# Filler matmuls in three phases to keep the tensor engine warm, with a reordered first operator square and merged row sums

A Trainium2 kernel in raw Bass, reviewed for correctness before it was run.

## The reference

~~~python
import numpy as np
import jax
import jax.numpy as jnp
def _softmax(x, axis=-1):
    return jax.nn.softmax(x, axis=axis)
def _gelu(x):
    return jax.nn.gelu(x, approximate=True)
def _silu(x):
    return jax.nn.silu(x)
def _sigmoid(x):
    return jax.nn.sigmoid(x)
def _layernorm(x, axis=-1, eps=1e-05):
    m = jnp.mean(x, axis=axis, keepdims=True)
    v = jnp.var(x, axis=axis, keepdims=True)
    return (x - m) / jnp.sqrt(v + eps)
def _scatter_add(tgt, idx, src, axis=0):
    return tgt.at[idx].add(src)
def _segment_sum(src, seg, n):
    return jax.ops.segment_sum(src, seg, n)
kernel_name = 'mk_adj_resnorm_d4_adj_r2_63602a'
def setup_inputs(seed: int=0):
    np.random.seed(seed)
    _w = jnp.asarray
    def _rec_inputs():
        import jax
        import jax.numpy as jnp
        _gk = jax.random.key(seed)
        x = 7.22e-05 + 1 * jax.random.normal(jax.random.fold_in(_gk, 1), (16, 512, 128), jnp.float32)
        _a = jax.random.bernoulli(jax.random.fold_in(_gk, 2), 0.0078125, (512, 512))
        _a = jnp.logical_or(_a, jnp.swapaxes(_a, -1, -2))
        _a = jnp.logical_or(_a, jnp.eye(512, dtype=bool))
        _af = _a.astype(jnp.float32)
        _af = _af * jax.random.uniform(jax.random.fold_in(_gk, 3), (512, 512), jnp.float32, 0.05, 0.000976562)
        adj = _af
        return (x, adj)
    x, adj = _rec_inputs()
    def _L0_gnn_setup():
        import jax, jax.numpy as jnp
        import numpy as np
        N_STEPS = 8
        SPATIAL_SCALE = 1.0
        key = jax.random.key(seed)
        ks = jax.random.split(key, 6)
        B, N, D = (32, 512, 128)
        x = jax.random.normal(ks[0], (B, N, D), dtype=jnp.float32)
        adj_mx = jax.random.uniform(ks[1], (N, N), dtype=jnp.float32) / N
        alpha_train = jnp.ones((N,), dtype=jnp.float32)
        w = jnp.eye(D, dtype=jnp.float32) + 0.01 * jax.random.normal(ks[2], (D, D), dtype=jnp.float32)
        d = jax.random.uniform(ks[3], (D,), dtype=jnp.float32)
        fc_in_w = jax.random.normal(ks[4], (D, D), dtype=jnp.float32) * (1.0 / np.sqrt(D))
        fc_in_b = jnp.zeros((D,), dtype=jnp.float32)
        return {'x': x, 'adj_mx': adj_mx, 'alpha_train': alpha_train, 'w': w, 'd': d, 'fc_in_w': fc_in_w, 'fc_in_b': fc_in_b, 'vt': 0}
    _L0_gnn_all = _L0_gnn_setup()
    _L0_gnn_in = {k: v for k, v in _L0_gnn_all.items() if k in ('alpha_train', 'w', 'd', 'fc_in_w', 'fc_in_b')}
    del _L0_gnn_all
    def _L1_gnn_setup():
        import jax, jax.numpy as jnp
        import numpy as np
        B, T, D, H = (64, 1024, 128, 128)
        MAX_SKIP = 4
        def _lstm_last(Wih, Whh, bih, bhh, xs):
            N, _, Hd = xs.shape
            bias = bih + bhh
            def step(carry, x_t):
                h, c = carry
                g = x_t @ Wih.T + h @ Whh.T + bias
                i, f, gg, o = jnp.split(g, 4, axis=-1)
                c = jax.nn.sigmoid(f) * c + jax.nn.sigmoid(i) * jnp.tanh(gg)
                h = jax.nn.sigmoid(o) * jnp.tanh(c)
                return ((h, c), None)
            init = (jnp.zeros((N, Hd), xs.dtype), jnp.zeros((N, Hd), xs.dtype))
            (h_last, _), _ = jax.lax.scan(step, init, jnp.swapaxes(xs, 0, 1))
            return h_last
        key = jax.random.key(seed)
        ks = jax.random.split(key, 8)
        s = 0.05
        x = jax.random.normal(ks[0], (B, T, D), jnp.float32)
        adj = jax.random.uniform(ks[1], (T, T), jnp.float32) / T
        Wg0 = jax.random.normal(ks[2], (D, H), jnp.float32) * s
        bg0 = jnp.zeros((H,), jnp.float32)
        Wg1 = jax.random.normal(ks[3], (H, H), jnp.float32) * s
        bg1 = jnp.zeros((H,), jnp.float32)
        Wih = jax.random.normal(ks[4], (MAX_SKIP, 4 * H, H), jnp.float32) * s
        Whh = jax.random.normal(ks[5], (MAX_SKIP, 4 * H, H), jnp.float32) * s
        bih = jax.random.normal(ks[6], (MAX_SKIP, 4 * H), jnp.float32) * s
        bhh = jax.random.normal(ks[7], (MAX_SKIP, 4 * H), jnp.float32) * s
        return dict(x=x, adj=adj, Wg0=Wg0, bg0=bg0, Wg1=Wg1, bg1=bg1, Wih=Wih, Whh=Whh, bih=bih, bhh=bhh)
    _L1_gnn_all = _L1_gnn_setup()
    _L1_gnn_in = {k: v for k, v in _L1_gnn_all.items() if k in ('Wg0', 'bg0', 'Wg1', 'bg1', 'Wih', 'Whh', 'bih', 'bhh')}
    del _L1_gnn_all
    def _L2_gnn_setup():
        import jax, jax.numpy as jnp
        import numpy as np
        EPS = 1e-05
        def _batchnorm(x, gamma, beta):
            mu = jnp.mean(x, axis=0)
            var = jnp.var(x, axis=0)
            return (x - mu) * jax.lax.rsqrt(var + EPS) * gamma + beta
        key = jax.random.key(seed)
        ks = jax.random.split(key, 4)
        b, n, d, h, o = (32, 1024, 128, 256, 128)
        features = jax.random.normal(ks[0], (b, n, d), dtype=jnp.float32)
        A = jax.random.uniform(ks[1], (n, n), dtype=jnp.float32)
        lim1 = float(np.sqrt(6.0 / (d + h)))
        W1 = jax.random.uniform(ks[2], (h, d), minval=-lim1, maxval=lim1, dtype=jnp.float32)
        b1 = jnp.zeros((h,), jnp.float32)
        lim2 = float(np.sqrt(6.0 / (h + o)))
        W2 = jax.random.uniform(ks[3], (o, h), minval=-lim2, maxval=lim2, dtype=jnp.float32)
        b2 = jnp.zeros((o,), jnp.float32)
        g1 = jnp.ones((h,), jnp.float32)
        be1 = jnp.zeros((h,), jnp.float32)
        g2 = jnp.ones((o,), jnp.float32)
        be2 = jnp.zeros((o,), jnp.float32)
        return {'features': features, 'A': A, 'W1': W1, 'b1': b1, 'g1': g1, 'be1': be1, 'W2': W2, 'b2': b2, 'g2': g2, 'be2': be2}
    _L2_gnn_all = _L2_gnn_setup()
    _L2_gnn_in = {k: v for k, v in _L2_gnn_all.items() if k in ('W1', 'b1', 'g1', 'be1', 'W2', 'b2', 'g2', 'be2')}
    del _L2_gnn_all
    def _L3_gnn_setup():
        import jax, jax.numpy as jnp
        import numpy as np
        BT, N, D, HEADS, E = (512, 64, 128, 4, 256)
        LRELU_SLOPE = 0.2
        EPS = 1e-08
        key = jax.random.key(seed)
        ks = jax.random.split(key, 8)
        d = D
        return {'H': jax.random.normal(ks[0], (BT, N, d), jnp.float32), 'W_lin': jax.random.normal(ks[1], (d, d), jnp.float32) / np.sqrt(d).astype(np.float32), 'W_val': jax.random.normal(ks[2], (d, d), jnp.float32) / np.sqrt(d).astype(np.float32), 'a': jax.random.normal(ks[3], (HEADS, d // HEADS), jnp.float32), 'W_out': jax.random.normal(ks[4], (d, d), jnp.float32) / np.sqrt(d).astype(np.float32), 'A0': jax.random.uniform(ks[5], (N, N), jnp.float32), 'src': jax.random.randint(ks[6], (E,), 0, N, jnp.int32), 'dst': jax.random.randint(ks[7], (E,), 0, N, jnp.int32)}
    _L3_gnn_all = _L3_gnn_setup()
    _L3_gnn_in = {k: v for k, v in _L3_gnn_all.items() if k in ('W_lin', 'W_val', 'a', 'W_out', 'src', 'dst')}
    del _L3_gnn_all
    return {'x': x, 'adj': adj, 'L0_gnn_alpha_train': _L0_gnn_in['alpha_train'], 'L0_gnn_w': _L0_gnn_in['w'], 'L0_gnn_d': _L0_gnn_in['d'], 'L0_gnn_fc_in_w': _L0_gnn_in['fc_in_w'], 'L0_gnn_fc_in_b': _L0_gnn_in['fc_in_b'], 'L1_gnn_Wg0': _L1_gnn_in['Wg0'], 'L1_gnn_bg0': _L1_gnn_in['bg0'], 'L1_gnn_Wg1': _L1_gnn_in['Wg1'], 'L1_gnn_bg1': _L1_gnn_in['bg1'], 'L1_gnn_Wih': _L1_gnn_in['Wih'], 'L1_gnn_Whh': _L1_gnn_in['Whh'], 'L1_gnn_bih': _L1_gnn_in['bih'], 'L1_gnn_bhh': _L1_gnn_in['bhh'], 'L2_gnn_W1': _L2_gnn_in['W1'], 'L2_gnn_b1': _L2_gnn_in['b1'], 'L2_gnn_g1': _L2_gnn_in['g1'], 'L2_gnn_be1': _L2_gnn_in['be1'], 'L2_gnn_W2': _L2_gnn_in['W2'], 'L2_gnn_b2': _L2_gnn_in['b2'], 'L2_gnn_g2': _L2_gnn_in['g2'], 'L2_gnn_be2': _L2_gnn_in['be2'], 'L3_gnn_W_lin': _L3_gnn_in['W_lin'], 'L3_gnn_W_val': _L3_gnn_in['W_val'], 'L3_gnn_a': _L3_gnn_in['a'], 'L3_gnn_W_out': _L3_gnn_in['W_out'], 'L3_gnn_src': _L3_gnn_in['src'], 'L3_gnn_dst': _L3_gnn_in['dst']}
def reference(x, adj, L0_gnn_alpha_train, L0_gnn_w, L0_gnn_d, L0_gnn_fc_in_w, L0_gnn_fc_in_b, L1_gnn_Wg0, L1_gnn_bg0, L1_gnn_Wg1, L1_gnn_bg1, L1_gnn_Wih, L1_gnn_Whh, L1_gnn_bih, L1_gnn_bhh, L2_gnn_W1, L2_gnn_b1, L2_gnn_g1, L2_gnn_be1, L2_gnn_W2, L2_gnn_b2, L2_gnn_g2, L2_gnn_be2, L3_gnn_W_lin, L3_gnn_W_val, L3_gnn_a, L3_gnn_W_out, L3_gnn_src, L3_gnn_dst):
    import jax
    import jax.numpy as jnp
    def _L0_gnn_ref(x, adj_mx, alpha_train, w, d, fc_in_w, fc_in_b, vt):
        import jax, jax.numpy as jnp
        import numpy as np
        N_STEPS = 8
        SPATIAL_SCALE = 1.0
        x0 = jax.lax.stop_gradient(x)
        h = jnp.einsum('bnd,ed->bne', x, fc_in_w) + fc_in_b
        alph = jax.nn.sigmoid(alpha_train)[:, None]
        d_clamped = jnp.clip(d, 0.0, 1.0)
        w_eff = w * d_clamped @ w.T
        dt = jnp.float32(SPATIAL_SCALE / N_STEPS)
        def euler_step(h, _):
            ax = jnp.einsum('nm,bmd->bnd', adj_mx, h)
            f = alph * 0.5 * (ax - h) + h @ w_eff - h + x0
            return (h + dt * f, None)
        h, _ = jax.lax.scan(euler_step, h, None, length=N_STEPS)
        return h
    def _L1_gnn_ref(x, adj, Wg0, bg0, Wg1, bg1, Wih, Whh, bih, bhh):
        import jax, jax.numpy as jnp
        import numpy as np
        B, T, D, H = (64, 1024, 128, 128)
        MAX_SKIP = 4
        def _lstm_last(Wih, Whh, bih, bhh, xs):
            N, _, Hd = xs.shape
            bias = bih + bhh
            def step(carry, x_t):
                h, c = carry
                g = x_t @ Wih.T + h @ Whh.T + bias
                i, f, gg, o = jnp.split(g, 4, axis=-1)
                c = jax.nn.sigmoid(f) * c + jax.nn.sigmoid(i) * jnp.tanh(gg)
                h = jax.nn.sigmoid(o) * jnp.tanh(c)
                return ((h, c), None)
            init = (jnp.zeros((N, Hd), xs.dtype), jnp.zeros((N, Hd), xs.dtype))
            (h_last, _), _ = jax.lax.scan(step, init, jnp.swapaxes(xs, 0, 1))
            return h_last
        h = jax.nn.relu(jnp.einsum('ts,bsh->bth', adj, x @ Wg0 + bg0))
        h = jax.nn.relu(jnp.einsum('ts,bsh->bth', adj, h @ Wg1 + bg1))
        Bv, Tv, Hd = h.shape
        for p in range(1, MAX_SKIP + 1):
            nw = Tv // p
            wins = h[:, :nw * p, :].reshape(Bv * nw, p, Hd)
            last = _lstm_last(Wih[p - 1], Whh[p - 1], bih[p - 1], bhh[p - 1], wins)
            idx = jnp.arange(nw) * p + (p - 1)
            h = h.at[:, idx, :].set(last.reshape(Bv, nw, Hd))
        return h
    def _L2_gnn_ref(features, A, W1, b1, g1, be1, W2, b2, g2, be2):
        import jax, jax.numpy as jnp
        import numpy as np
        EPS = 1e-05
        def _batchnorm(x, gamma, beta):
            mu = jnp.mean(x, axis=0)
            var = jnp.var(x, axis=0)
            return (x - mu) * jax.lax.rsqrt(var + EPS) * gamma + beta
        b, n, d = features.shape
        A_norm = A + jnp.eye(n, dtype=A.dtype)
        deg = jnp.sum(A_norm, axis=0) + jnp.sum(A_norm, axis=1) - jnp.diagonal(A_norm)
        dinv = jax.lax.rsqrt(deg)
        A_hat = A_norm * dinv[:, None] * dinv[None, :]
        agg = jnp.einsum('nm,bmd->bnd', A_hat, features)
        x = agg.reshape(-1, d)
        h = jax.nn.relu(_batchnorm(x @ W1.T + b1, g1, be1))
        out = h @ W2.T + b2
        out = _batchnorm(out, g2, be2)
        return out.reshape(b, n, -1)
    def _L3_gnn_ref(H, W_lin, W_val, a, W_out, A0, src, dst):
        import jax, jax.numpy as jnp
        import numpy as np
        BT, N, D, HEADS, E = (512, 64, 128, 4, 256)
        LRELU_SLOPE = 0.2
        EPS = 1e-08
        bt, n, d = H.shape
        h, dh = a.shape
        Xq = (H @ W_lin.T).reshape(bt, n, h, dh)
        Xv = (H @ W_val.T).reshape(bt, n, h, dh)
        Qs = Xq[:, src]
        Kt = Xq[:, dst]
        e = jnp.einsum('behd,hd->beh', jax.nn.leaky_relu(Qs + Kt, LRELU_SLOPE), a)
        e = e + jnp.log(A0[src, dst] + EPS)[None, :, None]
        e_t = e.transpose(1, 0, 2)
        m = jax.ops.segment_max(e_t, src, num_segments=n)
        ex = jnp.exp(e_t - m[src])
        denom = jax.ops.segment_sum(ex, src, num_segments=n)
        attn = ex / denom[src]
        Vt = Xv[:, dst].transpose(1, 0, 2, 3)
        Y = jax.ops.segment_sum(attn[..., None] * Vt, src, num_segments=n)
        Y = Y.transpose(1, 0, 2, 3).reshape(bt, n, d)
        return Y @ W_out.T
    x = _layernorm(x + _L0_gnn_ref(x, adj, L0_gnn_alpha_train, L0_gnn_w, L0_gnn_d, L0_gnn_fc_in_w, L0_gnn_fc_in_b, 0), axis=-1)
    x = _layernorm(x + _L1_gnn_ref(x, adj, L1_gnn_Wg0, L1_gnn_bg0, L1_gnn_Wg1, L1_gnn_bg1, L1_gnn_Wih, L1_gnn_Whh, L1_gnn_bih, L1_gnn_bhh), axis=-1)
    x = _layernorm(x + _L2_gnn_ref(x, adj, L2_gnn_W1, L2_gnn_b1, L2_gnn_g1, L2_gnn_be1, L2_gnn_W2, L2_gnn_b2, L2_gnn_g2, L2_gnn_be2), axis=-1)
    x = _layernorm(x + _L3_gnn_ref(x, L3_gnn_W_lin, L3_gnn_W_val, L3_gnn_a, L3_gnn_W_out, adj, L3_gnn_src, L3_gnn_dst), axis=-1)
    return x
_drawn_inputs = setup_inputs
def setup_inputs(seed=0):
    import zlib
    import numpy as np
    out = dict(_drawn_inputs(seed))
    spreads = {'L0_gnn_alpha_train': (1.0, 0.6),
     'L0_gnn_fc_in_b': (0.0, 0.376),
     'L1_gnn_bg0': (0.0, 0.8),
     'L1_gnn_bg1': (0.0, 0.8),
     'L2_gnn_b1': (0.0, 0.8),
     'L2_gnn_g1': (1.0, 0.2),
     'L2_gnn_be1': (0.0, 0.1),
     'L2_gnn_b2': (0.0, 0.8),
     'L2_gnn_g2': (1.0, 0.2),
     'L2_gnn_be2': (0.0, 0.1)}
    factors = {'L1_gnn_Wg0': 8.0,
     'L1_gnn_Wg1': 8.0,
     'L1_gnn_Wih': 8.0,
     'L1_gnn_Whh': 8.0,
     'L1_gnn_bhh': 2.689}
    for name, (base, spread) in spreads.items():
        noise = np.random.default_rng([zlib.crc32(name.encode()), seed]).standard_normal(out[name].shape)
        drawn = base * np.exp(spread * noise) if base else spread * noise
        out[name] = jnp.asarray(drawn.astype(out[name].dtype))
    for name, factor in factors.items():
        out[name] = (out[name] * factor).astype(out[name].dtype)
    return out
~~~

## The kernel before

This version passed the check below.

Parts that the change does not touch are left out, as marked.

~~~python
import math
from contextlib import ExitStack
import concourse.bass as bass
from concourse import mybir
ALU = mybir.AluOpType
ACT = mybir.ActivationFunctionType
AX = mybir.AxisListType
F32 = mybir.dt.float32
F32R = mybir.dt.float32r
I32 = mybir.dt.int32
P = 128
EPS = 1e-5
N_STEPS = 8
DT = 1.0 / N_STEPS
BABY = 3
NCO = N_STEPS + 1
MAX_SKIP = 4
QB = 4
LOWEST = -3.0e38
def binom(n, k):
    return float(math.comb(n, k))
class Shared:
# ... lines 23 to 25 left out
        eng.wait_ge(sem, value)
def peeled(eng, n, step):
    step(0, n == 1)
    if n > 2:
        with eng.Fori(1, n - 1) as i:
            step(i, False)
    if n > 1:
        step(n - 1, True)
def peeled_two(eng, n, step):
    step(0, False)
    step(1, False)
    with eng.Fori(2, n - 1) as i:
        step(i, False)
    step(n - 1, True)
def product(pe, out, lhs, rhs, start=True, stop=True):
    pe.matmul(out, lhs[0], rhs[0], start=start, stop=False)
    pe.matmul(out, lhs[0], rhs[1], start=False, stop=False)
    return pe.matmul(out, lhs[1], rhs[0], start=False, stop=stop)
def low_part(eng, out, full, high):
    return eng.tensor_tensor(out, full, high.bitcast(F32), ALU.subtract)
def allocators(nc, ctx):
    def sb(name, shape, dt=F32):
        return ctx.enter_context(nc.sbuf_tensor(name, shape, dt))
    def sem(name):
        return ctx.enter_context(nc.semaphore(name))
    return sb, sem
def phase_operators(nc, sh, d):
    C, D, N = sh.C, sh.D, sh.N
    with ExitStack() as ctx:
        sb, sem = allocators(nc, ctx)
        w_nat = sb("w_nat", [P, D])
        wT = sb("wT", [P, D])
        wTd = sb("wTd", [P, D])
        fcw = sb("fcw", [P, D])
        dcol = sb("dcol", [P, 1])
        dclip = sb("dclip", [P, 1])
        bcol = sb("bcol", [P, 1])
# ... lines 63 to 66 left out
        L = sb("L", [P, C, N])
        Lh = sb("Lh", [P, C, N], F32R)
        Ll = sb("Ll", [P, C, N], F32R)
        RP = sb("RP", [P, NCO, D])
        Ef = sb("Ef", [P, NCO, D])
        groups = "ABCD"
        NG, W = len(groups), 4
        bsel = sb("bsel", [P, NCO, W])
        V = sb("V", [W, NG, D])
        pair = sb("pair", [P, C, 2])
        turned = sb("turned", [P, C, W])
        U = sb("U", [P, C, W], F32R)
        UT = sb("UT", [W, NG, N])
        NE = sh.NE
        K = NE // P
        R = sh.R
# ... lines 83 to 106 left out
        S = {n: sem(n) for n in names}
# ... lines 108 to 124 left out
        ALL_SET = 3 + len(sh.const_values) + 2
        block = ctx.enter_context(nc.Block())
        @block.sync
        def _(sp):
# ... lines 129 to 135 left out
            for q in range(sh.NB // QB):
# ... lines 137 to 139 left out
                if q == 0:
                    for k, name in enumerate(("src", "dst")):
                        sp.dma_start(ir[:, k, :], d[f"L3_gnn_{name}"].rearrange("(o e) -> o e", o=1)
                                     .broadcast_to([P, NE])).then_inc(S["ir_in"], 16)
            sp.wait_ge(S["dve_tile"], at["PERM"] + 1)
            sp.dma_start(sh.edges, ss[0:1, :, :].rearrange("p j e -> p (j e)")).then_inc(S["ss_done"], 16)
            sp.wait_ge(S["x_in"], 16 * C * (sh.NB // QB))
            sp.wait_ge(S["ss_done"], 16)
        @block.gpsimd
        def _(pool):
            pool.memset(sh.ident[:, :], 0.0).then_inc(S["memsets"], 1)
            pool.wait_ge(S["memsets"], 1)
            pool.affine_select(out=sh.ident[:, :], in_=sh.ident[:, :], compare_op=ALU.not_equal, fill=1.0,
# ... lines 153 to 159 left out
            for c in range(C):
                pool.wait_ge(S["lh_done"], c + 1)
                low_part(pool, Ll[:, c, :], L[:, c, :], Lh[:, c, :]).then_inc(S["ll_done"], 1)
            for k, value in enumerate(sh.const_values):
                pool.memset(sh.const[:, k, :], value).then_inc(S["memsets"], 1)
# ... lines 165 to 171 left out
        def _(act):
# ... lines 173 to 179 left out
            for c in range(C):
                act.wait_ge(S["l_done"], c + 1)
                act.activation(Lh[:, c, :], L[:, c, :], ACT.Copy).then_inc(S["lh_done"], 1)
            for name in his:
                act.wait_ge(S["pe_tile"], at[name] + 1)
                r, j = node_power(name)
                act.activation(sh.LT[r][0][:, j, :], bank(name), ACT.Copy).then_inc(S["hi_done"], 1)
                if name == "L3T2":
                    act.wait_ge(S["e_done"], 1)
                    act.activation(sh.E[0][:, :, :, :], Ef[:, :, :].rearrange("p (i r) d -> p r i d", r=BABY),
                                   ACT.Copy).then_inc(S["eh_done"], 1)
            act.wait_ge(S["dve_tile"], at["LG"] + 1)
            act.wait_ge(S["memsets"], ALL_SET)
            act.activation(sh.lg[:, :], weights[:, :], ACT.Ln, bias=tiny[0:R, 0:1])
        @block.vector
        def _(dve):
# ... lines 196 to 202 left out
            def split(name):
                dve.wait_ge(S["hi_done"], his.index(name) + 1)
                r, j = node_power(name)
                low_part(dve, sh.LT[r][1][:, j, :], bank(name), sh.LT[r][0][:, j, :]).then_inc(S["dve_tile"], 1)
            def copy(name, out, src):
                tile(name)
                dve.tensor_copy(out, src).then_inc(S["dve_tile"], 1)
            def vectors_split():
                link(dve.tensor_copy(U[:, :, 0:2], pair[:, :, :]))
# ... lines 212 to 214 left out
            def vectors_turned(g):
                name = f"T{groups[g]}"
                tile(name)
                ins = dve.tensor_copy(turned[:, :, :], bank(name)[:, 0:C * W].rearrange("p (c r) -> p c r", r=W))
                ins.then_inc(S["dve_tile"], 1)
                dve.wait_ge(S["dve_tile"], at[name] + 1)
                if g == 0:
                    dve.tensor_copy(pair[:, :, 0:1], turned[:, :, 0:1])
# ... lines 223 to 225 left out
                vectors_split()
            def row_sums(c0, c1):
                for c in range(c0, c1):
                    ins = dve.reduce_sum(sh.rs[:, c:c + 1], sh.A[:, c, :], AX.X)
                return ins
            dve.wait_ge(S["idn"], 1)
            dve.tensor_copy(RP[:, 0, :], sh.ident[:, :])
            tile("wT")
            link(dve.tensor_copy(wT[:, :], bank("wT")[:, 0:D]))
            dve.wait_ge(S["gate_done"], 1)
            link(dve.tensor_scalar(kappa[:, :], gate[:, :], 0.5 * DT, None, ALU.mult))
            link(dve.tensor_scalar(ldiag[:, :], kappa[:, :], -1.0, 1.0 - DT, ALU.mult, ALU.add))
            for c in range(C):
                dve.wait_ge(a_in[c], 16)
                link(dve.tensor_scalar(L[:, c, :], sh.A[:, c, :], kappa[:, c:c + 1], None, ALU.mult))
                own = L[:, c, c * P:(c + 1) * P]
                dve.scalar_tensor_tensor(own, sh.ident[:, :], ldiag[:, c:c + 1], own, ALU.mult, ALU.add)\
                    .then_inc(S["l_done"], 1)
            dve.wait_ge(S["dc_in"], 16)
            link(dve.tensor_scalar(dclip[:, :], dcol[:, :], 0.0, 1.0, ALU.max, ALU.min))
            dve.tensor_scalar(wTd[:, :], wT[:, :], dclip[:, 0:1], DT, ALU.mult, ALU.mult)\
                .then_inc(S["dve_tile"], 1)
            row_sums(0, 2)
            for j in range(C):
                split(f"LT{j}")
            copy("R", RP[:, 1, :], bank("R")[:, 0:D])
            link(row_sums(2, C))
            link(dve.tensor_tensor(pair[:, :, 1], sh.rs[:, :], kappa[:, :], ALU.mult))
            dve.wait_ge(S["memsets"], 5)
            link(dve.tensor_tensor(pair[:, :, 1], pair[:, :, 1], ldiag[:, :], ALU.add))
            vectors_split()
            split("L2T0")
            copy("R2", RP[:, 2, :], bank("R2")[:, 0:D])
            dve.wait_ge(S["ic_in"], 32)
            link(dve.tensor_copy(icf[:, :, :], icol[:, :, :]))
            link(dve.scalar_tensor_tensor(at_edgef[:, :], icf[:, 0, :], float(N), icf[:, 1, :], ALU.mult, ALU.add))
            dve.tensor_copy(at_edge[:, :], at_edgef[:, :]).then_inc(S["at_done"], 1)
            dve.wait_ge(S["iota_done"], 2)
            dve.wait_ge(S["ir_in"], 32)
            dve.tensor_copy(iof[:, :], iota[:, :])
            dve.tensor_copy(sh.ioc[:, :], iotac[:, :])
            link(dve.tensor_copy(irf[:, :, :], ir[:, :, :]))
            dve.scalar_tensor_tensor(keyr[:, :], irf[:, 0, :], float(NE), iof[:, :], ALU.mult, ALU.add)
            link(dve.scalar_tensor_tensor(keyc[:, :], icf[:, 0, :], float(NE), sh.ioc[:, 0:K], ALU.mult, ALU.add))
            split("L2T1")
            tile("UA")
            dve.tensor_scalar(UT[:, 0, :], bank("UA")[0:W, :], sh.ident[0:W, 2:3], None, ALU.add)\
                .then_inc(S["dve_tile"], 1)
            copy("R34", RP[:, 3:5, :], bank("R34")[:, 0:2 * D].rearrange("p (k d) -> p k d", d=D))
            for k in range(K):
# ... lines 276 to 294 left out
            def start_e(name, k0, n):
                tile(name)
                for k in range(n):
                    j = N_STEPS - k0 - k
                    ins = dve.tensor_scalar(Ef[:, j, :], bank(name)[:, k * D:(k + 1) * D], binom(N_STEPS, j),
                                            None, ALU.mult)
                ins.then_inc(S["dve_tile"], 1)
            def forcing(i):
                for j in range(N_STEPS - i):
# ... lines 304 to 316 left out
            ins.then_inc(S["spread_done"], 1)
            dve.wait_ge(S["dve_tile"], at["FR8"] + 1)
            link(forcing(0))
            vectors_out(2)
# ... lines 321 to 328 left out
            forcing(7).then_inc(S["e_done"], 1)
            split("L3T2")
            dve.wait_ge(S["eh_done"], 1)
            low_part(dve, sh.E[1][:, :, :, :], Ef[:, :, :].rearrange("p (i r) d -> p r i d", r=BABY),
                     sh.E[0][:, :, :, :])
            split("L3T3")
            copy("BIAS", sh.bias0[:, :, :], bank("BIAS").rearrange("p (c d) -> p c d", d=D))
        @block.tensor
        def _(pe):
            def begin(name, needs=()):
                upto = max([at[name] - 7] + [at[n] + 1 for n in needs])
                if upto > 0:
                    pe.wait_ge(S["dve_tile"], upto)
            def done(ins):
                ins.then_inc(S["pe_tile"], 1)
            def r_power(name, k, n, needs):
                begin(name, [needs])
                done(pe.matmul(bank(name)[:, 0:n * D], RP[:, k, :], RP[:, 1:n + 1, :], start=True, stop=True))
            def l_power(r, j):
                begin(f"L{r}T{j}", [] if r == 2 else [f"L{r - 1}T{C - 1}"])
                for k in range(C):
                    rows = slice(j * P, (j + 1) * P)
                    if r == 2 and j == 0:
                        pe.wait_ge(S["ll_done"], k + 1)
                        pe.wait_ge(S["dve_tile"], at[f"LT{k}"] + 1)
                    ins = product(pe, bank(f"L{r}T{j}"), (Lh[:, k, rows], Ll[:, k, rows]),
                                  (sh.LT[r - 2][0][:, k, :], sh.LT[r - 2][1][:, k, :]),
                                  start=(k == 0), stop=(k == C - 1))
                done(ins)
            def vectors(g):
                name = f"U{groups[g]}"
                begin(name, [] if g == 0 else [f"L2T{C - 1}"])
                pe.wait_ge(S["u_done"], g + 1)
                high, low = sh.LT[0 if g == 0 else 1]
                for k in range(C):
                    pe.matmul(bank(name)[0:W, :], U[:, k, :], high[:, k, :], start=(k == 0), stop=False)
                for k in range(C):
                    ins = pe.matmul(bank(name)[0:2, :], U[:, k, 0:2], low[:, k, :], start=False, stop=(k == C - 1))
                done(ins)
            def turn(g):
                name = f"T{groups[g]}"
                begin(name, [f"U{groups[g]}"])
                for c in range(C):
                    ins = pe.transpose(bank(name)[:, c * W:(c + 1) * W], UT[:, g, c * P:(c + 1) * P],
                                       sh.ident[0:W, 0:W])
                done(ins)
            def forced(name, k0, n):
                begin(name, ["R58"])
                done(pe.matmul(bank(name)[:, 0:n * D], fcw[:, :], RP[:, k0:k0 + n, :], start=True, stop=True))
            pe.wait_ge(S["w_in"], 16)
            pe.wait_ge(S["idn"], 1)
            done(pe.transpose(bank("wT")[:, 0:D], w_nat[:, :], sh.ident[:, :]))
            for c in range(C):
                pe.wait_ge(S["l_done"], c + 1)
                for j in range(C):
                    ins = pe.transpose(bank(f"LT{j}")[:, c * P:(c + 1) * P], L[:, c, j * P:(j + 1) * P],
                                       sh.ident[:, :])
                    if c == C - 1:
                        done(ins)
            begin("R", ["wT"])
            done(pe.matmul(bank("R")[:, 0:D], wTd[:, :], wT[:, :], start=True, stop=True))
            l_power(2, 0)
            r_power("R2", 1, 1, "R")
            l_power(2, 1)
            vectors(0)
            r_power("R34", 2, 2, "R2")
            l_power(2, 2)
            r_power("R58", 4, 4, "R34")
            l_power(2, 3)
            begin("PERM")
            pe.wait_ge(S["perm_done"], 1)
            for j in (0, 1):
                for k in range(K):
                    ins = pe.matmul(bank("PERM")[:, j * NE:(j + 1) * NE], idxb[:, j, k, :], perm[:, k, :],
                                    start=(k == 0), stop=(k == K - 1))
            done(ins)
            begin("SMALL")
            for q in range(K):
                for k in range(K):
                    ins = pe.matmul(bank("SMALL")[:, q:q + 1], perm[:, k, q * P:(q + 1) * P], icf[:, 0, k:k + 1],
                                    start=(k == 0), stop=(k == K - 1))
            done(ins)
            turn(0)
            pe.wait_ge(S["fc_in"], 16)
# ... lines 413 to 447 left out
class NormBuffers:
# ... lines 449 to 460 left out
    def apply_on_dve(self, dve, n, b, chunks=None, other=None):
        scale, shift = other or (self.scale, self.shift)
        C = self.sh.C
# ... lines 464 to 468 left out
def take_over(nc, sh, later):
    C, D, N, NB, J, NE = sh.C, sh.D, sh.N, sh.NB, sh.J, sh.NE
# ... lines 471 to 511 left out
def phase_main(nc, sh, d):
    C, D, N, NB = sh.C, sh.D, sh.N, sh.NB
    NQ = NB // QB
    I, F, G, O = range(4)
    with ExitStack() as ctx:
        sb, sem = allocators(nc, ctx)
        AT = (sb("ATh", [P, C, N], F32R), sb("ATl", [P, C, N], F32R))
# ... lines 519 to 533 left out
        LS = sb("LS", [P, 8, N], F32R)
        WI = sb("WI", [P, 2, 2, 4, D], F32R)
        WH = sb("WH", [P, 2, 4, D], F32R)
# ... lines 537 to 551 left out
        J, K = sh.J, sh.NE // P
# ... lines 553 to 560 left out
        H = (sh.A, H1)
# ... lines 562 to 570 left out
        spill = nc.dram_tensor("lstm_weights", (2 * MAX_SKIP - 1, P, 2 * 4 * D), F32, kind="Internal").ap()
# ... lines 572 to 580 left out
        S = {n: sem("m_" + n) for n in names}
# ... lines 582 to 588 left out
        NS = len(steps)
        NF = sum(t > 0 for _, t, _ in steps)
        HS = sum(t < p_ - 1 for p_, t, _ in steps)
# ... lines 592 to 606 left out
        HF = NS - HS
# ... lines 608 to 613 left out
        NSET = len(set_tiles)
        DEG = set_tiles.index(("deg", 0))
        FIRST_SUMS = set_tiles.index(("rs", 0))
# ... lines 617 to 662 left out
        HELD = 3
# ... lines 664 to 687 left out
        WORK = {"xt": 43, "y": 68, "b": 156, "t": 272, "s": 272, "c": 68, "r": 43, "at": 43, "wt": 43, "a": 68, "w": 68}
# ... lines 689 to 706 left out
        NEAR = 150
        FILL = {(1, True): 450, (2, True): 700, (2, False): 360, (3, True): 660, (3, False): 430, (4, True): 520,
                (4, False): 350}
        EVACUATED = ("xt", "b", "t", "s", "v", "r", "at", "wt", "w")
# ... lines 711 to 859 left out
        def _(pe):
            def set_up(n):
# ... lines 862 to 864 left out
                if kind in ("rs", "deg"):
                    pe.wait_ge(S["ones_done" if kind == "rs" else "roots_done"], 1)
                    pe.matmul(sh.psum[:, n % 4, :], ones, diag, start=True, stop=True).then_inc(S["set_mm"], 1)
                    return
                if kind[0] == "W":
# ... lines 870 to 1004 left out
            def from_state(q, k):
# ... lines 1006 to 1012 left out
                for gate in gates_of(t):
                    product(pe, sh.psum[:, gate, 0:n], (WH[:, 0, gate, :], WH[:, 1, gate, :]),
                            (hh[:, s % 2, 0:n], hl[:, s % 2, 0:n]), start=False).then_inc(gate_mm[gate], 1)
            for item in order:
                kind, at = item[0], item[1:]
# ... lines 1018 to 1192 left out
        def _(dve):
# ... lines 1194 to 1208 left out
            def taps_low(q, b, r):
                name = ("y", q, b, r) if r else ("xt", q, b)
                high_, low = y_of(q, b)
                dve.wait_ge(S["ring_hi"], high[name] + 1)
                low_part(dve, low[:, r, :], bank(ring[name]), high_[:, r, :]).then_inc(S["ring_free"], 1)
            def combined(q, b, c):
                name = ("b", q, b, c)
                dve.wait_ge(S["ring_hi"], high[name] + 1)
                low_part(dve, B2l[:, c, b % 2, :], bank(ring[name])[:, 2 * D:3 * D], B2h[:, c, b % 2, :])
                xb = sh.X[:, c, QB * q + b, :]
# ... lines 1219 to 1224 left out
            def diffused(q, a, j):
# ... lines 1226 to 1229 left out
                xs = sh.X[:, chunks(j), pair_rows(q, a), :]
                dve.tensor_tensor(xs, by_pair(bank(n)), xs, ALU.add).then_inc(S["ring_free"], 1)
            own = [0]
            def link(ins):
                own[0] += 1
                ins.then_inc(S["n_own"], 1)
                dve.wait_ge(S["n_own"], own[0])
            def variances(rows, work):
                n = rows.stop - rows.start
                stats = norm.stats[:, rows, :]
# ... lines 1240 to 1252 left out
            def first_variances(q, a):
                n = QB * q + 2 * a
                wait(dve, S["x1_done"], n)
                variances(slice(C * n, C * (n + 2)), n1work).then_inc(S["var1_done"], 1)
            def first_shifts(q, a):
                dve.wait_ge(S["root1_done"], 2 * q + a + 1)
                dve.scalar_tensor_tensor(n1shift[:, :], n1work[:, 0, :], -0.5, n1scale[:, :], ALU.mult, ALU.mult)\
                    .then_inc(S["ln1_done"], 1)
            def conv_mixed(q, b, layer):
# ... lines 1262 to 1266 left out
                else:
                    dve.wait_ge(S["ring_hi"], high[name] + 1)
                    low_part(dve, ycl[:, m, :], bank(n), ych[:, m, :]).then_inc(S["ring_free"], 1)
            def conv_out(q, b, layer):
# ... lines 1271 to 1295 left out
            def second_variances(q, b0, b1):
                variances(slice(C * (QB * q + b0), C * (QB * q + b1)), n2work).then_inc(S["var2_done"], 1)
            def second_shifts(q, b0, b1):
                cols = slice(C * b0, C * b1)
                dve.wait_ge(S["root2_done"], norms.index((q, b0, b1)) + 1)
                dve.scalar_tensor_tensor(norm.shift[:, cols], n2work[:, 0, 0:C * (b1 - b0)], -0.5, norm.scale[:, cols],
                                         ALU.mult, ALU.mult).then_inc(S["rstd_done"], 1)
# ... lines 1303 to 1327 left out
            def weights_out(i):
                n = ring["wt", i]
                tiles = bank(n).rearrange("p (k h) -> p k h", h=P)
                if i == 0:
                    dve.wait_ge(S["ring_hi"], high["wt", 0] + 1)
                    low_part(dve, sh.WT[1][:, :, :], tiles[:, 0:J, :], sh.WT[0][:, :, :])
                    dve.tensor_copy(sh.W2T[:, :, :], tiles[:, J:2 * J, :]).then_inc(S["ring_free"], 1)
# ... lines 1335 to 1337 left out
            def aggregate_low(b):
                dve.wait_ge(S["ring_hi"], high["a", b] + 1)
                low_part(dve, bn["GHl"][:, b % 2, :], bank(ring["a", b]), bn["GHh"][:, b % 2, :])\
                    .then_inc(S["ring_free"], 1)
            def widened_stats(b, j):
                dve.wait_ge(S["ring_hi"], high["w", b, j] + 1)
                dve.bn_stats(sh.st1[:, j, b, :], sh.hidden[:, b, j, :]).then_inc(S["ring_free"], 1)
            def edge_masks(c):
# ... lines 1346 to 1372 left out
            def hidden(q, k):
# ... lines 1374 to 1380 left out
                else:
                    done = HS * q + hs_before(k) + 1
                    dve.tensor_tensor(go, go, tcs[:, 0:n], ALU.mult).then_inc(S["c_own2"], 1)
                    dve.wait_ge(S["c_own2"], 2 * done - 1)
                    dve.tensor_copy(hh[:, s % 2, 0:n], go).then_inc(S["c_own2"], 1)
                    dve.wait_ge(S["c_own2"], 2 * done)
                    low_part(dve, hl[:, s % 2, 0:n], go, hh[:, s % 2, 0:n]).then_inc(S["hs_done"], 1)
            def row_sum_diagonal():
# ... lines 1389 to 1544 left out
def phase_batchnorm(nc, sh, d):
    C, D, N, NB = sh.C, sh.D, sh.N, sh.NB
    NP, NQ = NB // 2, NB // QB
    J = d["L2_gnn_W1"].shape[0] // P
    with ExitStack() as ctx:
# ... lines 1550 to 1552 left out
        U = nc.alloc_sbuf_tensor_at("U", [P, J * QB, N], F32, offset=sh.free_from)
        assert sh.free_from + J * QB * N * 4 <= sh.free_to
        O2 = sh.outputs = nc.alloc_sbuf_tensor_at("O2", [P, NB, N], F32, offset=sh.outputs_at)
        R, NE, NH, DH = sh.R, sh.NE, *d["L3_gnn_a"].shape
# ... lines 1557 to 1573 left out
                 "ost_done", "acol_in", "wide0")
        S = {n: sem("b_" + n) for n in names}
        block = ctx.enter_context(nc.Block())
        @block.sync
        def _(sp):
            sp.dma_start(acol[:, :], d["L3_gnn_a"].rearrange("h (e o) -> (h e) o", o=1)).then_inc(S["acol_in"], 16)
            sp.wait_ge(S["acol_in"], 16)
        @block.tensor
        def _(pe):
            def second(i, last):
                for b in range(QB):
                    n = QB * i + b
                    wait(pe, S["o_out"], n - QB + 1)
                    for j in range(J):
                        pe.wait_ge(S["u_done"], J * n + j + 1)
                        ins = pe.matmul(sh.psum[:, 4 + b, :], sh.W2T[:, j, :], U[:, J * b + j, :], start=(j == 0),
                                        stop=(j == J - 1))
                    ins.then_inc(S["o_mm"], 1)
            peeled(pe, NQ, second)
        @block.scalar
        def _(act):
            def second(i, last):
                for b in range(QB):
                    n = QB * i + b
                    wait(act, S["o_mm"], n - QB + 1)
                    for j in range(J):
                        act.activation(U[:, J * b + j, :], H1[:, bass.ds(n, 1), j, :].rearrange("p o n -> p (o n)"),
                                       ACT.Relu, bias=bsh[:, j:j + 1], scale=bsc[:, j:j + 1]).then_inc(S["u_done"], 1)
            act.wait_ge(S["bn_done"], 1)
            peeled(act, NQ, second)
        @block.vector
        def _(dve):
            chain = [0]
            def link(ins):
                chain[0] += 1
                ins.then_inc(S["own"], 1)
                dve.wait_ge(S["own"], chain[0])
            def batch_norm(js, k):
# ... lines 1612 to 1615 left out
                dve.wait_ge(S["brstd"], k + 1)
                cols = slice(js[0], js[-1] + 1)
                link(dve.tensor_tensor(bsc[:, cols], bsc[:, cols], par[:, 1, :], ALU.mult))
                link(dve.tensor_tensor(bsh[:, cols], bmv[:, cols, 0], bsc[:, cols], ALU.mult))
# ... lines 1620 to 1625 left out
            def second(i, last):
                for b in range(QB):
                    n = QB * i + b
                    dve.wait_ge(S["o_mm"], n + 1)
                    dve.tensor_scalar(O2[:, bass.ds(n, 1), :], sh.psum[:, 4 + b, :], par2[:, 0, 0:1], None, ALU.add)\
                        .then_inc(S["o_out"], 1)
                    if not isinstance(i, int) or n >= 1:
# ... lines 1633 to 1653 left out
        def _(pool):
# ... lines 1655 to 1661 left out
            batch_norm(slice(0, J), 0)
            batch_norm(slice(J, J + 1), 1)
def phase_attention(nc, sh, d, out):
    C, D, N, NB = sh.C, sh.D, sh.N, sh.NB
    NE = sh.NE
    K = NE // P
    NH, DH = d["L3_gnn_a"].shape
    NQ = NB // QB
    R = sh.R
    AHEAD, BEHIND = 5, 9
    with ExitStack() as ctx:
        sb, sem = allocators(nc, ctx)
        GZ, GsT, WT, lg = sh.GZ, sh.GsT, sh.aWT, sh.lg
        pf, pr, same, wide = sh.pf, sh.pr, sh.same, sh.wide
        UV = sb("aUV", [P, NB, 2 * NE])
        V = UV[:, :, NE:2 * NE].rearrange("p n (k d) -> p n k d", k=K)
        XH = sb("aXH", [P, 2, N], F32R)
        XL = sb("aXL", [P, 2, N], F32R)
        assert nc.sbuf_base <= sh.consts_at
        sb("constants", [P, (sh.free_to - nc.sbuf_base) // 4])
        Z = sb("aZ", [P, QB, N])
        Y = sb("aY", [P, QB, N])
# ... lines 1684 to 1688 left out
        inverse = sb("inverse", [P, NQ, K * R])
        aT = sb("aT", [P, K, NB, NH])
        va = sb("va", [P, QB, K, D])
        vah = sb("vah", [P, QB, K, D], F32R)
        val = sb("val", [P, QB, K, D], F32R)
        norms = [(sb(f"n{k}work", [P, 3, NB * C]), sb(f"n{k}scale", [P, NB * C]), sb(f"n{k}shift", [P, NB * C]))
                 for k in (3, 4)]
        assert nc.sbuf_base <= sh.outputs_at
        O2, tmp = sh.outputs, sh.A
        norm = sh.norm
        names = ("z_done", "pe_dve", "dve_free", "pe_act", "act_free", "sc_mm", "own", "var3", "root3", "shift3",
                 "var4", "root4", "shift4", "x3_dve", "x3_act", "xh_done", "xl_done", "lr_done", "sc_done", "sd_done", "ex_done",
                 "soft", "va_done", "va_hi", "va_lo", "x4_dve", "x4_act", "stored")
        S = {n: sem("a_" + n) for n in names}
        GROUPS3 = [(0, 1), (1, 2), (2, 3)] + [(b, min(b + 2, NB)) for b in range(3, NB, 2)]
        GROUPS4 = [(0, 4), (4, 7), (7, 9), (9, 11), (11, 13), (13, 15), (15, 16)]
        def first_part():
            return [("z", 0), ("z", 1), ("T", 0), ("z", 2), ("s3", 0), ("v3", 0), ("p3", 0), ("T", 1), ("z", 3), ("s3", 1),
                    ("v3", 1), ("p3", 1), ("T", 2), ("z", 4), ("sh3", 0), ("ap3", 0), ("xs", 0), ("s3", 2), ("v3", 2),
                    ("sh3", 1), ("ap3", 1), ("xs", 1), ("p3", 2), ("T", 3), ("s3", 3)]
        def slot(k):
            t, m = k + AHEAD, k - BEHIND
            g, part = divmod(k - 6, QB)
            softmax = part if 0 <= g < NQ else None
            closing = False
            ready = [i for i, (b0, b1) in enumerate(GROUPS3) if b1 == t and k > 1] + [2] * (k == 0) + [3] * (k == 1)
            items = [("p3", i) for i in ready if i > 2]
            if 0 <= m + 1 < NB:
                items += [("vh", m + 1)]
            if k == 0:
                items += [("z", t)]
            if t + 1 < NB:
                items += [("z", t + 1)]
            if 0 <= k - 2 < NB:
                items += [("lr", k - 2)]
            if softmax == 0:
                items += [("sc", g), ("mx", g), ("df", g)]
# ... lines 1726 to 1739 left out
            if 4 <= k + 2 < NB:
                items += [("xs", k + 2)]
            if softmax == 0 and not closing:
                items += [("ex", g)]
            if 0 <= k - 1 < NB:
                items += [("U", k - 1)]
            if softmax == 1 and not closing:
                items += [("at", g), ("ec", g)]
            items += [("sh3", i) for i in ready]
            items += [("ap3", n) for n in ((2,), (3, 4))[k] if n < NB] if k < 2 else [("ap3", k + 3)] * (k + 3 < NB)
            if k < 2:
                items += [("xs", k + 2)]
# ... lines 1752 to 1806 left out
        DVE_BANKS, ACT_BANKS = (0, 1, 6), (2, 3, 4, 5)
# ... lines 1808 to 1825 left out
        def _(sp):
            ov = out.rearrange("b (c p) d -> p c b d", p=P)
            done = halved = 0
            for item in order:
                if item[0] == "ap4":
                    n = item[1]
                    done, halved = done + 1, halved + (len(chunks4(n)[0]) > 0)
                    if chunks4(n)[0]:
                        sp.wait_ge(S["x4_dve"], halved)
                    sp.wait_ge(S["x4_act"], done)
                    sp.dma_start(ov[:, :, n, :], sh.X[:, :, n, :]).then_inc(S["stored"], 16)
            sp.wait_ge(S["stored"], 16 * NB)
        @block.tensor
        def _(pe):
# ... lines 1840 to 1861 left out
            def project_edges(n):
# ... lines 1863 to 1866 left out
                for k in range(K):
                    cols = slice(NE + k * P, NE + (k + 1) * P)
                    ins = pe.matmul(to[:, cols], Z[:, n % QB, cols], WT[:, 1, :], start=True, stop=True)
                ins.then_inc(S["pe_act"], 1)
            def scores(n):
# ... lines 1872 to 1874 left out
                pe.wait_ge(S["lr_done"], n + 1)
                pe.matmul(sh.psum[0:R, 7, 0:NE], wide[:, R - NH - NH * b:2 * R - NH - NH * b], lr[:, b, :],
                          start=(b == 0), stop=(b == QB - 1)).then_inc(S["sc_mm"], 1)
            def attention_turned(g):
                to = dve_bank(("at", g))
                pe.wait_ge(S["ex_done"], g + 1)
                begin_dve(("at", g))
                for k in range(K):
                    ins = pe.transpose(to[:, k * R:(k + 1) * R], s2[:, g, k * P:(k + 1) * P], sh.ident[0:R, 0:R])
                ins.then_inc(S["pe_dve"], 1)
            def denominators(g):
                to = dve_bank(("dn", g))
                pe.wait_ge(S["dve_free"], dve_ring["at", g] + 1)
                begin_dve(("dn", g))
                for k in range(K):
                    for j in range(K):
                        ins = pe.matmul(to[:, k * R:(k + 1) * R], same[:, j, k * P:(k + 1) * P],
                                        exT[:, g, j * R:(j + 1) * R], start=(j == 0), stop=(j == K - 1))
                ins.then_inc(S["pe_dve"], 1)
            def scatter(n):
                pe.wait_ge(S["va_lo"], n + 1)
                begin_act(("S", n))
                for k in range(K):
                    for part in (vah, val):
                        ins = pe.matmul(act_bank(("S", n)), part[:, n % QB, k, :], GsT[:, k, :],
                                        start=(k == 0 and part is vah), stop=(k == K - 1 and part is val))
                ins.then_inc(S["pe_act"], 1)
            def project(n):
                pe.wait_ge(S["act_free"], act_ring["S", n] + 1)
                begin_dve(("P", n))
                for c in range(C):
                    cols = slice(c * P, (c + 1) * P)
                    ins = pe.matmul(dve_bank(("P", n))[:, cols], Y[:, n % QB, cols], WT[:, 2, :], start=True, stop=True)
                ins.then_inc(S["pe_dve"], 1)
            for kind, n in order:
                if kind == "T":
                    turned(n)
                elif kind == "G":
                    gather(n)
                elif kind == "U":
                    project_edges(n)
                elif kind == "W":
                    scores(n)
                elif kind == "at":
                    attention_turned(n)
                elif kind == "dn":
                    denominators(n)
                elif kind == "S":
                    scatter(n)
                elif kind == "P":
                    project(n)
        @block.scalar
        def _(act):
            def normalized(n):
                wait(act, S["pe_dve"], dve_ring["T", n - QB] + 1 if n >= QB else 0)
                act.activation(tmp[:, n % QB, :], O2[:, n, :], ACT.Identity, bias=sh.bsh[:, sh.J:sh.J + 1],
                               scale=sh.bsc[:, sh.J:sh.J + 1]).then_inc(S["z_done"], 1)
            def split_x(n):
# ... lines 1933 to 1936 left out
                act.activation(by_chunk(XH[:, n % 2, :]), xb(n), ACT.Copy).then_inc(S["xh_done"], 1)
            def evacuate(item, to):
                act.wait_ge(S["pe_act"], act_ring[item] + 1)
                act.activation(to, act_bank(item), ACT.Copy).then_inc(S["act_free"], 1)
            def exponentials(g):
                act.wait_ge(S["sd_done"], g + 1)
# ... lines 1943 to 1976 left out
        def _(dve):
# ... lines 1978 to 1990 left out
            def row_stats(item):
                dve.wait_ge(S["dve_free"], dve_ring[item] + 1)
                return norm.take_stats(dve, item[1])
            def variances(rows, work):
                stats = norm.stats[:, rows, :]
                a, b, c = (work[:, k, rows] for k in range(3))
# ... lines 1997 to 2001 left out
            def rows_of(groups, g):
                return slice(C * groups[g][0], C * groups[g][1])
            def shifts(k, g, rows):
                work, scale, shift = norms[k - 3]
                dve.wait_ge(S[f"root{k}"], g + 1)
# ... lines 2007 to 2034 left out
            for item in order:
# ... lines 2036 to 2053 left out
                elif kind == "sc":
                    dve.wait_ge(S["sc_mm"], QB * n + QB)
                    dve.tensor_tensor(sco[:, n, :], sh.psum[0:R, 7, 0:NE], lg[:, :], ALU.add).then_inc(S["sc_done"], 1)
                elif kind == "mx":
                    maximum(n)
# ... lines 2059 to 2106 left out
def diffusion_gnn_stack(nc, out, **d):
# ... lines 2108 to 2111 left out
    with ExitStack() as ctx:
# ... lines 2113 to 2119 left out
        sh.psum = ctx.enter_context(nc.psum_tensor("psum", [P, 8, 512], F32))
# ... lines 2121 to 2128 left out
        sh.edges = nc.dram_tensor("edges", (1, 2 * sh.NE), F32, kind="Internal").ap()
        sh.degrees = nc.dram_tensor("degrees", (1, sh.N), F32, kind="Internal").ap()
# ... lines 2131 to 2148 left out
OUTPUT_SHAPE = (16, 512, 128)
def kernel(**inputs):
# ... lines 2151 to 2155 left out
    for name, value in inputs.items():
        a = np.ascontiguousarray(value)
        arrays[f"in_{name}"] = a
        tensors[name] = nc.dram_tensor(f"in_{name}", a.shape, mybir.dt.from_np(a.dtype), kind="ExternalInput").ap()
    out = nc.dram_tensor("out", OUTPUT_SHAPE, F32, kind="ExternalOutput").ap()
# ... lines 2161 to 2164 left out
~~~

## The change

The change keeps the PE clock from dropping in stretches where it would wait for other engines. It issues short runs of throwaway matmuls into PSUM space that holds no live result, during operator set-up, around the batch-norm loop and early in attention. The first square of the node operator now starts its high-by-high products as soon as the high parts exist and adds the two correction products afterwards. The Vector engine's row sums move behind the LT splits and the copy of R, so that the PE gets its operands sooner.

~~~diff
--- before.py
+++ after.py
@@ -40,8 +40,11 @@
 def product(pe, out, lhs, rhs, start=True, stop=True):
     pe.matmul(out, lhs[0], rhs[0], start=start, stop=False)
     pe.matmul(out, lhs[0], rhs[1], start=False, stop=False)
     return pe.matmul(out, lhs[1], rhs[0], start=False, stop=stop)
+def keep_busy(pe, out, lhs, rhs, n):
+    for _ in range(n):
+        pe.matmul(out, lhs, rhs, start=True, stop=True)
 def low_part(eng, out, full, high):
     return eng.tensor_tensor(out, full, high.bitcast(F32), ALU.subtract)
 def allocators(nc, ctx):
     def sb(name, shape, dt=F32):
@@ -244,13 +247,12 @@
             dve.wait_ge(S["dc_in"], 16)
             link(dve.tensor_scalar(dclip[:, :], dcol[:, :], 0.0, 1.0, ALU.max, ALU.min))
             dve.tensor_scalar(wTd[:, :], wT[:, :], dclip[:, 0:1], DT, ALU.mult, ALU.mult)\
                 .then_inc(S["dve_tile"], 1)
-            row_sums(0, 2)
             for j in range(C):
                 split(f"LT{j}")
             copy("R", RP[:, 1, :], bank("R")[:, 0:D])
-            link(row_sums(2, C))
+            link(row_sums(0, C))
             link(dve.tensor_tensor(pair[:, :, 1], sh.rs[:, :], kappa[:, :], ALU.mult))
             dve.wait_ge(S["memsets"], 5)
             link(dve.tensor_tensor(pair[:, :, 1], pair[:, :, 1], ldiag[:, :], ALU.add))
             vectors_split()
@@ -343,15 +345,27 @@
                 ins.then_inc(S["pe_tile"], 1)
             def r_power(name, k, n, needs):
                 begin(name, [needs])
                 done(pe.matmul(bank(name)[:, 0:n * D], RP[:, k, :], RP[:, 1:n + 1, :], start=True, stop=True))
+            def first_square(rows):
+                to, (high, low) = bank("L2T0"), sh.LT[0]
+                for k in range(C):
+                    pe.wait_ge(S["lh_done"], k + 1)
+                    pe.wait_ge(S["hi_done"], his.index(f"LT{k}") + 1)
+                    pe.matmul(to, Lh[:, k, rows], high[:, k, :], start=(k == 0), stop=False)
+                for k in range(C):
+                    pe.wait_ge(S["ll_done"], k + 1)
+                    pe.matmul(to, Ll[:, k, rows], high[:, k, :], start=False, stop=False)
+                    pe.wait_ge(S["dve_tile"], at[f"LT{k}"] + 1)
+                    ins = pe.matmul(to, Lh[:, k, rows], low[:, k, :], start=False, stop=(k == C - 1))
+                done(ins)
             def l_power(r, j):
                 begin(f"L{r}T{j}", [] if r == 2 else [f"L{r - 1}T{C - 1}"])
+                rows = slice(j * P, (j + 1) * P)
+                if r == 2 and j == 0:
+                    first_square(rows)
+                    return
                 for k in range(C):
-                    rows = slice(j * P, (j + 1) * P)
-                    if r == 2 and j == 0:
-                        pe.wait_ge(S["ll_done"], k + 1)
-                        pe.wait_ge(S["dve_tile"], at[f"LT{k}"] + 1)
                     ins = product(pe, bank(f"L{r}T{j}"), (Lh[:, k, rows], Ll[:, k, rows]),
                                   (sh.LT[r - 2][0][:, k, :], sh.LT[r - 2][1][:, k, :]),
                                   start=(k == 0), stop=(k == C - 1))
                 done(ins)
@@ -377,9 +391,13 @@
                 done(pe.matmul(bank(name)[:, 0:n * D], fcw[:, :], RP[:, k0:k0 + n, :], start=True, stop=True))
             pe.wait_ge(S["w_in"], 16)
             pe.wait_ge(S["idn"], 1)
             done(pe.transpose(bank("wT")[:, 0:D], w_nat[:, :], sh.ident[:, :]))
+            idle = bank("L2T1")[:, 0:P]
+            keep_busy(pe, idle, sh.ident[:, :], sh.ident[:, :], 6)
             for c in range(C):
+                if c == 2:
+                    keep_busy(pe, idle, sh.ident[:, :], sh.ident[:, :], 3)
                 pe.wait_ge(S["l_done"], c + 1)
                 for j in range(C):
                     ins = pe.transpose(bank(f"LT{j}")[:, c * P:(c + 1) * P], L[:, c, j * P:(j + 1) * P],
                                        sh.ident[:, :])
@@ -1588,9 +1606,12 @@
                         pe.wait_ge(S["u_done"], J * n + j + 1)
                         ins = pe.matmul(sh.psum[:, 4 + b, :], sh.W2T[:, j, :], U[:, J * b + j, :], start=(j == 0),
                                         stop=(j == J - 1))
                     ins.then_inc(S["o_mm"], 1)
+            masks = sh.GZ[:, 0, :, :]
+            keep_busy(pe, sh.psum[:, 0, :], sh.GsT[:, 0, 0:P], masks, 12)
             peeled(pe, NQ, second)
+            keep_busy(pe, sh.psum[:, 0, :], sh.GsT[:, 0, 0:P], masks, 16)
         @block.scalar
         def _(act):
             def second(i, last):
                 for b in range(QB):
@@ -1703,9 +1724,9 @@
         GROUPS3 = [(0, 1), (1, 2), (2, 3)] + [(b, min(b + 2, NB)) for b in range(3, NB, 2)]
         GROUPS4 = [(0, 4), (4, 7), (7, 9), (9, 11), (11, 13), (13, 15), (15, 16)]
         def first_part():
             return [("z", 0), ("z", 1), ("T", 0), ("z", 2), ("s3", 0), ("v3", 0), ("p3", 0), ("T", 1), ("z", 3), ("s3", 1),
-                    ("v3", 1), ("p3", 1), ("T", 2), ("z", 4), ("sh3", 0), ("ap3", 0), ("xs", 0), ("s3", 2), ("v3", 2),
+                    ("v3", 1), ("p3", 1), ("T", 2), ("busy", 0), ("z", 4), ("sh3", 0), ("ap3", 0), ("xs", 0), ("s3", 2), ("v3", 2),
                     ("sh3", 1), ("ap3", 1), ("xs", 1), ("p3", 2), ("T", 3), ("s3", 3)]
         def slot(k):
             t, m = k + AHEAD, k - BEHIND
             g, part = divmod(k - 6, QB)
@@ -1908,8 +1929,10 @@
                 ins.then_inc(S["pe_dve"], 1)
             for kind, n in order:
                 if kind == "T":
                     turned(n)
+                elif kind == "busy":
+                    keep_busy(pe, sh.psum[:, 7, :], GsT[:, 0, 0:P], GZ[:, 0, :, :], 24)
                 elif kind == "G":
                     gather(n)
                 elif kind == "U":
                     project_edges(n)
~~~

## The check

The check is the build for the chip, then a run in the instruction-level simulator with its race detector on. The run must end, and the outputs must be finite and agree with the reference within bounds. The ways it can end:

A. it passes
B. a data race: two accesses to the same memory (SBUF, PSUM or DRAM) that nothing orders, a PSUM bank conflict among them
C. a semaphore race: a wait that different increments can meet, or an increment or clear that is not ordered with a wait and can change what the wait sees
D. deadlock or hang: instructions wait on each other for ever, whether the build finds the cycle, the simulator stops, or the run times out
E. NaN or inf turns up in an output or on the way
F. wrong values: finite, but they differ from the reference by more than the check allows
G. a read of memory that was never written or still holds another tile's data, or an access out of bounds
H. the build refuses the kernel: no space, an operand or instruction that the hardware rules do not allow, or a check of the builder such as low-precision accumulation
I. the chip stops the program with an error

## The review, before the run

**Riskiest: where the set-up filler writes.** The filler goes to `idle = bank("L2T1")[:, 0:P]`. `bank` is not shown, but the visible counts fix its rotation.

- PE completes tiles in the order wT, LT0 to LT3, R, L2T0, R2, L2T1. DVE releases them in the same order, so `at["wT"]` is 0, `at["R2"]` is 7 and `at["L2T1"]` is 8.
- `begin` waits for `dve_tile >= at[name] - 7`, so a tile may start once the tile eight places earlier is released. There are eight banks (`[P, 8, 512]`). If any eight consecutive tiles hold distinct banks, tile n+8 must take the bank of tile n.
- L2T1 therefore sits in wT's bank. The real L2T1 is protected by `begin`, which waits for `dve_tile >= 1`, and that value comes from `wTd`.

The filler calls no `begin`. PE runs `done(pe.transpose(bank("wT")[:, 0:D], ...))` and then at once six matmuls onto columns 0 to 127 of that bank. D is 128, so these are exactly the bytes of wT.

The reader is DVE: `tile("wT")`, then `link(dve.tensor_copy(wT[:, :], bank("wT")[:, 0:D]))`. It waits only for `pe_tile >= 1`, which the transpose supplies. Nothing makes the six filler writes wait for that copy. PE's next wait, `l_done >= 1`, comes after them.

This is an unordered PE write against a DVE read of the same bank, partitions and columns. The Trainium skill's PSUM page says the chip does not arbitrate such a pair and raises a collision error. If the fillers win, the copy gets an identity (ident times ident) instead of w transposed, which spoils `wTd`, R and all the R powers. The race detector should object first. R2's bank, tile 7, is the one not yet used at that point.

The three fillers at `c == 2` come after `l_done >= 2`. DVE reaches that only after the linked wT copy, so they are ordered.

**first_square.** It forms the same three products per k as before.
- `Lh` is guarded by `lh_done`, the LT high part by `hi_done`, `Ll` by `ll_done` and the LT low part by `dve_tile >= at[LTk] + 1`.
- Start is only on the first matmul and stop only on the last. Bank 6 has no earlier tile.
- ACT makes all `Lh` parts and then the LT highs in `his` order, and neither waits for L2T0. There is no cycle.

**Row sums.** `link(row_sums(0, C))` still precedes the read of `sh.rs`. All of `sh.A` was waited for in the L loop. Only position changes.

**Batch norm.** The loop writes banks 4 to 7, and the filler writes bank 0, which no shown code in this phase touches. `GZ` and `GsT` must have been filled in the main phase. Those lines are hidden, so a small doubt remains about an early read.

**Attention.** Bank 7 is otherwise written only by `scores`, which come later on the same engine and start with `start=(b == 0)`. The DVE and ACT rings exclude bank 7. The new `("busy", 0)` item has the usual two fields, and the engines already skip kinds that are not theirs. `GsT[:, 0, 0:P]` and `GZ[:, 0, :, :]` suit a 512-column output, assuming NE is 256 as in the reference.

**Numerics and operands.** Filler results are never meant to be read, and each filler is a closed start/stop group. The fp32 ident matmul is of a kind the kernel already uses.

Least trusted place: `idle = bank("L2T1")[:, 0:P]` and the six fillers right after the wT transpose.

Chances: A 7%, B 84%, C 1%, D 1%, E 1%, F 3%, G 2%, H 1%, I 0%.

Forecast: B

## The result

The version failed with a data race.

~~~text
PsumBankConflict: PSUM bank conflict (core 0): DVE READ(psum) and the earlier PE WRITE(psum) both use PSUM bank 0, partitions 0-31, and nothing orders them: the earlier instruction is PE instruction #7 and engine DVE is only synchronized with PE instructions through #1. Two engines may not access one 2048-byte PSUM bank within the same 32-partition quadrant at the same time, reads included and whether or not their bytes overlap (here partitions 0-127 on PE and 0-127 on DVE): the bank is one single-ported RAM per partition and the hardware does not arbitrate. On trn2 the NEFF runs to completion and NRT reports TRAINIUM_NC_ERROR_TYPE_PSUM_COLLISION (NRT_EXEC_COMPLETED_WITH_ERR, code 1004), a colliding read can return corrupted data and a colliding Activation or DVE write is mostly dropped; measured for every pairing of a PE write, an Activation read or write and a DVE read or write in one block, clean across quadrants and across banks. Order the two with a semaphore wait, or put them on different banks. (neuron-cc's scheduler fences such pairs, in a pass concourse does not run; Tile serializes the accesses to each PSUM bank.)
Prior Instruction I-396 :  PE Matmult out=[dt.float32@psum_set:[[4096, 128], [1, 128]]] in=[dt.float32@ident_set:[[128, 128], [1, 128]], dt.float32@ident_set:[[128, 128], [1, 128]]] start_tensor_calc=True stop_tensor_calc=True tile_size=(128, 128) tile_position=(0, 0) 
Current Instruction I-167 : DVE TensorCopy wait:S[pe_tile]>=1 out=[dt.float32@wT_set:[[128, 128], [1, 128]]] in=[dt.float32@psum_set:[[4096, 128], [1, 128]]]  update:S[own]++1
~~~

## The repair

A later version passed the same check. Against the failing version:

~~~diff
--- before.py
+++ after.py
@@ -386,19 +386,19 @@
                     ins = pe.transpose(bank(name)[:, c * W:(c + 1) * W], UT[:, g, c * P:(c + 1) * P],
                                        sh.ident[0:W, 0:W])
                 done(ins)
             def forced(name, k0, n):
                 begin(name, ["R58"])
                 done(pe.matmul(bank(name)[:, 0:n * D], fcw[:, :], RP[:, k0:k0 + n, :], start=True, stop=True))
             pe.wait_ge(S["w_in"], 16)
             pe.wait_ge(S["idn"], 1)
             done(pe.transpose(bank("wT")[:, 0:D], w_nat[:, :], sh.ident[:, :]))
-            idle = bank("L2T1")[:, 0:P]
+            idle = bank("R2")[:, 0:P]
             keep_busy(pe, idle, sh.ident[:, :], sh.ident[:, :], 6)
             for c in range(C):
                 if c == 2:
                     keep_busy(pe, idle, sh.ident[:, :], sh.ident[:, :], 3)
                 pe.wait_ge(S["l_done"], c + 1)
                 for j in range(C):
                     ins = pe.transpose(bank(f"LT{j}")[:, c * P:(c + 1) * P], L[:, c, j * P:(j + 1) * P],
                                        sh.ident[:, :])
                     if c == C - 1:
~~~

## Why

The fault is the pair of lines `idle = bank("L2T1")[:, 0:P]` and `keep_busy(pe, idle, sh.ident[:, :], sh.ident[:, :], 6)`, placed directly after `done(pe.transpose(bank("wT")[:, 0:D], w_nat[:, :], sh.ident[:, :]))`.

The body of `bank` is not printed, but the visible order of tiles gives its rotation. PE completes wT, LT0, LT1, LT2, LT3, R, L2T0, R2 and L2T1 as tiles 0 to 8. PSUM has eight banks (`[P, 8, 512]`), and `begin` lets a tile start only after the tile eight places earlier has been released (`at[name] - 7`). L2T1 is therefore given wT's bank. The tool confirms this: it names bank 0 for both accesses.

The real L2T1 is safe there because `l_power` calls `begin`. With `at["L2T1"]` equal to 8, that is a wait for `dve_tile >= 1`, which the write of `wTd` satisfies after the copy out of wT. The filler calls no `begin`. It borrows the tile's bank without the tile's wait.

The order of events is as follows.

1. PE instruction #1 is the transpose of w into the wT bank. Its `done` raises `pe_tile` to 1.
2. PE instructions #2 to #7 are the six fillers. They write columns 0 to 127 of the same bank, and D is 128, so they cover all of wT. None of them signals DVE or waits for it.
3. DVE runs `link(dve.tensor_copy(wT[:, :], bank("wT")[:, 0:D]))`, which waits for `pe_tile >= 1` only.

So DVE is "only synchronized with PE instructions through #1", while the earlier write is "PE instruction #7". The printed operands agree. The prior instruction multiplies `ident_set` by `ident_set`, and the current one is the copy into `wT_set` with `S[pe_tile]>=1`.

More than a shared bank is at stake: the fillers use `start=True` and overwrite w transposed before the DVE copy is known to have taken it. A copy that came after them would read the identity.

The repair changes one line, to `idle = bank("R2")[:, 0:P]`. R2 is tile 7, the last of the first eight, so no earlier tile of this phase has held its bank and no reader is pending on it. The real R2 matmul follows on PE with `start=True` and overwrites what the fillers left. DVE's copy of R2 waits for R2's own `pe_tile` increment, which comes after all nine set-up fillers in PE order. The conflicting accesses are gone, so this is a cure and does not merely silence the check.

The three fillers at `c == 2` moved to the new bank with `idle`. They were already ordered in the failing version, because PE had passed `l_done >= 2`, which DVE gives only after the linked wT copy.

`first_square`, the merged `row_sums(0, C)` and the fillers in batch norm and attention are unchanged in the version that passed, so they have no part in the failure.

Keeping the old bank and calling `begin("L2T1")` before the fillers would also order them (not run), but PE would then stand idle until `wTd` is written.

The evidence does not show what output the failing version would have given, since the detector stopped it first.

## On a chip

Yes, it can do harm: the Trainium skill's PSUM page says a PE write and a VectorE read in one bank and quadrant at the same time raise an error, and that the colliding read mostly returns wrong data. If the two do not overlap but the fillers finish first, the code shows that the copy takes the identity in place of w transposed. Which of these happens, if either, depends on timing that no run here shows.

## The review in hindsight

The review named the cause and chose the right letter. The deciding step was to turn a tile name into a physical bank: "L2T1 therefore sits in wT's bank." It took `at["L2T1"]` as 8 from the order of completions and used the 7 in `begin` together with the eight banks, although the body of `bank` was left out. The tool's "PSUM bank 0" bears the inference out.

The second step was to ask what DVE's wait covers. The review found that it "waits only for `pe_tile >= 1`, which the transpose supplies", and that PE has no wait before `l_done`. That matches the tool's instructions #1 and #7.

It also separated the six early fillers from the three at `c == 2`, and pointed to R2's bank as unused, which is the bank the repair takes. It called that bank "the one not yet used", which is too narrow: of the tiles in the order above, PE had written only wT by then. The small doubt about an early read of the masks in batch norm was closed by the later version, which keeps that filler and passes.

## What to carry to other kernels

When throwaway matmuls are added, work out which physical PSUM bank they write and who still has to read it at that point in the program. A tile name in a rotating ring can also stand for the bank of an earlier tile, and a write there has to be ordered after that tile's last read, which the ring's own wait does for the real tile. A wait on the producer's increment does not cover what the same engine issues after it, so check that the bank of each scratch write holds no live result or open accumulation group, and that a wait orders the write after any access by another engine still pending on that bank.
